# A change to a kernel

A Trainium2 kernel in Tile for eight cores. Each change is traced through the code before it is run; then its result is given, and at the end why.

## The inputs

From the reference program:

~~~python
kernel_name = 'mk_flamingo_gated_d1_seqx_r4_73050d'
~~~

The reference program's inputs, by name, type and shape, before any split over the cores:

~~~text
x: bfloat16 [8, 256, 512]
ctx_2048: bfloat16 [8, 256, 512]
g_xattn: bfloat16 [1]
g_ffn: bfloat16 [1]
L0_xattn_time_decay: bfloat16 [512]
L0_xattn_time_first: bfloat16 [512]
L0_ffn_Wg: bfloat16 [512, 4]
L0_ffn_bg: bfloat16 [4]
L0_ffn_W1: bfloat16 [4, 512, 2048]
L0_ffn_W2: bfloat16 [4, 2048, 512]
~~~

## The kernel

This version passes the check below.

~~~python
import ml_dtypes
import numpy as np
import concourse.bass as bass
from concourse import mybir
from concourse.libnrt import PhysicalAddress, get_dma_mask_from_physical, logical_to_physical_core_id
BF = mybir.dt.bfloat16
F32 = mybir.dt.float32
F16 = mybir.dt.float16
A = mybir.AluOpType
AF = mybir.ActivationFunctionType
GROUP = [list(range(8))]
EPS = 1e-5
CAP = 512
PASSES = 3
WARM0 = 14
SCALE = 1024.0
STEPS = [SCALE * 128.0 ** -(k + 1) for k in range(PASSES)]
MARK = 1024.0
CAPX = 40.0
def input_shard_spec():
    core = ("core_a", "core_b", "hbm")
    expert = ("core_a", "core_b")
    return {
        "x": (core, None, None),
        "ctx_2048": (core, None, None),
        "L0_ffn_W1": (expert, None, None),
        "L0_ffn_W2": (expert, None, None),
    }
def _consts():
    p = np.arange(128)
    f = np.zeros((128, 144), np.float32)
    f[:, 0:128] = np.eye(128)
    f[:, 128] = (p + 1) * STEPS[0]
    for q in range(4):
        f[:, 132 + q] = q * 128 + p
    f[:, 136:144] = [1 - (c % 2) * 256 for c in range(8)]
    b = np.full((128, 384), 1.0 / 512, np.float32)
    b[:, 0:128] = np.eye(128)
    b[:, 128:256] = -np.eye(128)
    h = np.zeros((128, 1536), np.float32)
    h[:, 0:128] = np.eye(128)
    h[:, 128:256] = (p[:, None] < p[None, :]).astype(np.float32) - 1.0 + MARK * np.eye(128)
    h[:, 256:384] = 1.0
    h[:, 384:640] = np.arange(1, 257) + MARK
    for k in range(PASSES):
        h[:, 640 + 128 * k : 768 + 128 * k] = STEPS[k]
        h[:, 1024 + 128 * k : 1152 + 128 * k] = (p + 1) * STEPS[k]
    s1 = np.zeros((32, 16, 128), np.float32)
    for j in range(16):
        s1[2 * j : 2 * j + 2, j] = 1.0
    s2 = np.zeros((32, 8, 2, 128), np.float32)
    for i in range(8):
        s2[i, i, 0] = 1.0
        s2[8 + i, i, 1] = 1.0
    sl = np.concatenate([s1.reshape(32, -1), s2.reshape(32, -1)], axis=1)
    return f, b.astype(ml_dtypes.bfloat16), h.astype(np.float16), sl.astype(np.float16)
def kernel(tc, ins, outs):
    nc = tc.nc
    x, ctx, out = ins["x"], ins["ctx_2048"], outs[0]
    W1, W2 = ins["L0_ffn_W1"], ins["L0_ffn_W2"]
    pid = nc.vector.partition_id()
    exp_id = nc.vector.snap(pid // 2)
    cf_np, cb_np, ch_np, sel_np = _consts()
    with tc.sbuf_pool(name="sb", bufs=1) as sb, tc.sbuf_pool(name="wk", bufs=2) as wk, tc.psum_pool(name="ps", bufs=1) as ps:
        count = [0]
        def bank(i, dt=F32, n=1):
            count[0] += 1
            return ps.tile([128, n * (512 if dt == F32 else 1024)], dt, name=f"bank{i}_{count[0]}", offset=i * 2048)
        def t(shape, dt, name):
            return sb.tile(shape, dt, name=name)
        V, S, P, T = nc.vector, nc.scalar, nc.gpsimd, nc.tensor
        S.preload_act_table_set("natural_log_exp_and_others")
        zz = t([128, 256], BF, "zz")
        V.memset(zz[:], 0.0)
        xb = t([128, 2, 512], BF, "xb")
        for a in range(2):
            nc.sync.dma_start(out=xb[:, a], in_=x[0][a * 128 : (a + 1) * 128])
        cf = t([128, 144], F32, "cf")
        nc.sync.dma_start(out=cf[:], in_=nc.inline_tensor(cf_np, name="cf_const")[:])
        cb = t([128, 384], BF, "cb")
        nc.sync.dma_start(out=cb[:], in_=nc.inline_tensor(cb_np, name="cb_const")[:])
        tdu = t([128, 2, 4], BF, "tdu")
        nc.sync.dma_start(out=tdu[:, 0], in_=ins["L0_xattn_time_decay"][:].rearrange("(p c) -> p c", c=4))
        nc.sync.dma_start(out=tdu[:, 1], in_=ins["L0_xattn_time_first"][:].rearrange("(p c) -> p c", c=4))
        wg = t([128, 4, 4], BF, "wg")
        nc.scalar.dma_start(out=wg[:], in_=ins["L0_ffn_Wg"][:].rearrange("(p c) e -> p c e", c=4))
        vb = t([128, 2, 512], BF, "vb")
        nc.scalar.dma_start(out=vb[:], in_=ctx[0].rearrange("(a p) f -> p a f", p=128))
        gb = t([128, 8], BF, "gb")
        P.dma_start(out=gb[:, 0:1], in_=ins["g_xattn"][:].partition_broadcast(128))
        P.dma_start(out=gb[:, 1:2], in_=ins["g_ffn"][:].partition_broadcast(128))
        P.dma_start(out=gb[:, 2:6], in_=ins["L0_ffn_bg"][:].partition_broadcast(128))
        ch = t([128, 1536], F16, "ch")
        nc.sync.dma_start(out=ch[:], in_=nc.inline_tensor(ch_np, name="ch_const")[:])
        sel = t([32, 4096], F16, "sel")
        nc.sync.dma_start(out=sel[:], in_=nc.inline_tensor(sel_np, name="sel_const")[:])
        w1 = t([128, 4, 2048], BF, "w1")
        w1v = W1[0].rearrange("(d p) h -> p d h", p=128)
        for h in range(2):
            nc.sync.dma_start(out=w1[:, :, h * 1024 : (h + 1) * 1024], in_=w1v[:, :, h * 1024 : (h + 1) * 1024])
        w2 = t([128, 16, 512], BF, "w2")
        w2v = W2[0].rearrange("(h p) d -> p h d", p=128)
        for h in range(2):
            nc.sync.dma_start(out=w2[:, h * 8 : (h + 1) * 8], in_=w2v[:, h * 8 : (h + 1) * 8])
        I32 = cf[:, 0:128]
        slotid = cf[:, 132:136]
        Ibf, nIbf, cb512 = cb[:, 0:128], cb[:, 128:256], cb[:, 256:384]
        Ih, Umark, ones, iota1 = ch[:, 0:128], ch[:, 128:256], ch[:, 256:384], ch[:, 384:640]
        stepm = [ch[:, 640 + 128 * k : 768 + 128 * k] for k in range(PASSES)]
        stepr = [ch[0:1, 1024 + 128 * k : 1152 + 128 * k] for k in range(PASSES)]
        sel1 = sel[:, 0:2048].rearrange("k (j m) -> k j m", j=16)
        sel2 = sel[:, 2048:4096].rearrange("k (i r m) -> k i r m", i=8, r=2)
        F = [t([128, 7, 256], BF, f"F{i}") for i in range(4)]
        epsc = t([128, 1], F32, "epsc")
        V.memset(epsc[:], EPS)
        ccap = t([128, 1], F32, "ccap")
        V.memset(ccap[:], CAPX)
        l8 = t([128, 2, 8], F32, "l8")
        V.memset(l8[:], -1e30)
        PP = t([128, 4, 257], BF, "PP")
        V.memset(PP[:, :, 0:1], -1e30)
        AA = t([128, 4, 257], F32, "AA")
        V.memset(AA[:, :, 0:1], 0.0)
        BB = t([128, 4, 257], F32, "BB")
        V.memset(BB[:, :, 0:1], 0.0)
        wg5 = t([128, 4, 5], F32, "wg5")
        V.memset(wg5[:, :, 4:5], 1.0 / 512)
        o512 = t([128, 128], F32, "o512")
        V.memset(o512[:], 1.0 / 512)
        order = {mybir.EngineType.DVE, mybir.EngineType.Activation, mybir.EngineType.PE}
        with tc.manual_schedule(engines=order):
            st1 = t([128, 2, 6], F32, "st1")
            mv1 = t([128, 2, 2], F32, "mv1")
            rs1 = t([128, 2], F32, "rs1")
            nm1 = t([128, 1], F32, "nm1")
            kf = t([128, 2, 512], F32, "kf")
            def rstd(a):
                S.activation(out=rs1[:, a : a + 1], in_=mv1[:, a, 1:2], func=AF.Ln, bias=epsc[:], scale=1.0)
                S.activation(out=rs1[:, a : a + 1], in_=rs1[:, a : a + 1], func=AF.Exp, scale=-0.5)
            for a in range(2):
                V.bn_stats(out=st1[:, a], in_=xb[:, a])
                V.bn_aggr(out=mv1[:, a], in_=st1[:, a])
                rstd(a)
            V.scalar_tensor_tensor(out=nm1[:], in0=mv1[:, 0, 0:1], scalar=-1.0, in1=rs1[:, 0:1], op0=A.mult, op1=A.mult)
            S.activation(out=kf[:, 0], in_=xb[:, 0], func=AF.Identity, scale=rs1[:, 0:1], bias=nm1[:])
            V.tensor_scalar(out=kf[:, 1], in0=xb[:, 1], scalar1=mv1[:, 1, 0:1], scalar2=rs1[:, 1:2], op0=A.subtract, op1=A.mult)
            wdec = t([128, 4], F32, "wdec")
            S.activation(out=wdec[:], in_=tdu[:, 0], func=AF.Exp)
            V.tensor_scalar(out=wdec[:], in0=wdec[:], scalar1=-1.0, scalar2=None, op0=A.mult)
            ucap = t([128, 4], F32, "ucap")
            V.tensor_scalar(out=ucap[:], in0=tdu[:, 1], scalar1=-1.0, scalar2=CAPX, op0=A.mult, op1=A.add)
            warmb = bank(7)
            def warm(n, dst):
                for _ in range(n):
                    T.matmul(dst, zz[:, 0:128], zz[:], start=True, stop=True)
            warm(WARM0, warmb[:, 0:256])
            kps = {}
            xps, vps = bank(2, BF), bank(3, BF)
            vT = t([128, 4, 256], BF, "vT")
            def tr_k(dst, c, start, stop):
                for a in range(2):
                    T.matmul(dst[:, a * 128 : (a + 1) * 128], kf[:, a, c:512:4], I32, start=start and a == 0, stop=stop and a == 1, is_transpose=True)
            for c in range(4):
                for a in range(2):
                    T.transpose(xps[:, c * 256 + a * 128 : c * 256 + a * 128 + 128], xb[:, a, c:512:4], Ibf)
            for c in range(4):
                for a in range(2):
                    T.transpose(vps[:, c * 256 + a * 128 : c * 256 + a * 128 + 128], vb[:, a, c:512:4], Ibf)
            tg = t([128, 2], F32, "tg")
            tgr = t([128, 2], F32, "tgr")
            bgf = t([128, 4], F32, "bgf")
            base = t([128, 1], F32, "base")
            sw = t([128, 4], F32, "sw")
            x2T = t([128, 4, 256], F32, "x2T")
            sq = t([128, 4, 256], F32, "sq")
            W = [dict() for _ in range(4)]
            def w_(c, nm):
                W[c][nm] = wk.tile([128, 256], F32, name=f"{nm}{c}", tag=nm)
                return W[c][nm]
            def kscan(c):
                kps[c] = bank(c % 2)
                tr_k(kps[c][:, 0:256], c, True, True)
                V.tensor_tensor_scan(out=PP[:, c, 1:257], data0=wdec[:, c : c + 1].to_broadcast([128, 256]), data1=kps[c][:, 0:256], initial=-1e30, op0=A.add, op1=A.max)
            def diffs(c):
                pprev, pcur = PP[:, c, 0:256], PP[:, c, 1:257]
                dz, zb = bank(4 + c % 2), bank(6 + c % 2)
                W[c]["dz"], W[c]["zb"] = dz, zb
                tr_k(dz[:, 0:256], c, True, False)
                tr_k(dz[:, 256:512], c, False, False)
                T.matmul(dz[:, 256:512], nIbf, pcur, start=False, stop=False)
                T.matmul(dz[:, 0:256], nIbf, pprev, start=False, stop=True)
                T.matmul(zb[:, 0:256], Ibf, pprev, start=True, stop=False)
                T.matmul(zb[:, 0:256], nIbf, pcur, start=False, stop=True)
            def copyv(c):
                S.copy(out=vT[:, c], in_=vps[:, c * 256 : (c + 1) * 256])
            def exps(c):
                dz, zb = W[c]["dz"], W[c]["zb"]
                e1, e2, ed, cl = (w_(c, n) for n in ("ea", "eb", "ed", "cl"))
                S.activation(out=e2[:], in_=dz[:, 256:512], func=AF.Exp)
                S.activation(out=e1[:], in_=zb[:, 0:256], func=AF.Exp, bias=wdec[:, c : c + 1])
                S.activation(out=cl[:], in_=dz[:, 0:256], func=AF.Relu, bias=ucap[:, c : c + 1], scale=-1.0)
                S.activation(out=ed[:], in_=cl[:], func=AF.Exp, bias=ccap[:], scale=-1.0)
            def evs(c):
                ev, num = w_(c, "ev"), w_(c, "num")
                P.tensor_tensor(out=ev[:], in0=W[c]["eb"][:], in1=vT[:, c], op=A.mult)
                P.tensor_tensor(out=num[:], in0=W[c]["ed"][:], in1=vT[:, c], op=A.mult)
            def scans(c):
                V.tensor_tensor_scan(out=BB[:, c, 1:257], data0=W[c]["ea"][:], data1=W[c]["eb"][:], initial=0.0, op0=A.mult, op1=A.add)
                V.tensor_tensor_scan(out=AA[:, c, 1:257], data0=W[c]["ea"][:], data1=W[c]["ev"][:], initial=0.0, op0=A.mult, op1=A.add)
            def dens(c, eng):
                den = w_(c, "den")
                eng.tensor_tensor(out=den[:], in0=W[c]["ed"][:], in1=BB[:, c, 0:256], op=A.add)
            def recs(c):
                ln, ri, den = w_(c, "ln"), w_(c, "ri"), W[c]["den"]
                S.activation(out=ln[:], in_=den[:], func=AF.Ln)
                S.activation(out=ri[:], in_=ln[:], func=AF.Exp, scale=-1.0)
            def fin(c):
                num = W[c]["num"]
                V.tensor_tensor(out=num[:], in0=num[:], in1=AA[:, c, 0:256], op=A.add)
                V.tensor_tensor(out=num[:], in0=num[:], in1=W[c]["ri"][:], op=A.mult)
                V.scalar_tensor_tensor(out=x2T[:, c], in0=num[:], scalar=tg[:, 0:1], in1=xps[:, c * 256 : (c + 1) * 256], op0=A.mult, op1=A.add)
            def stat(c):
                if c == 3:
                    S.activation(out=sq[:, c], in_=x2T[:, c], func=AF.Square)
                else:
                    P.tensor_tensor(out=sq[:, c], in0=x2T[:, c], in1=x2T[:, c], op=A.mult)
            def rpsx(c):
                for a in range(2):
                    T.matmul(rps[:, a * 8 : a * 8 + 5], x2T[:, c, a * 128 : (a + 1) * 128], wg5[:, c], start=(c == 0 and a == 0), stop=False)
            def rpsq(c):
                for a in range(2):
                    T.matmul(rps[:, a * 8 + 5 : a * 8 + 6], sq[:, c, a * 128 : (a + 1) * 128], o512[:, 0:1], start=False, stop=(c == 3 and a == 1))
            for c in range(4):
                copyv(c)
            statb = bank(3)
            rps = statb[:, 64:128]
            kscan(0)
            kscan(1)
            for c in range(4):
                T.matmul(statb[:, 0:4], cb512, wg[:, c], start=(c == 0), stop=(c == 3))
            diffs(0)
            exps(0)
            evs(0)
            diffs(1)
            V.tensor_copy(bgf[:], gb[:, 2:6])
            V.tensor_copy(sw[:], statb[:, 0:4])
            V.tensor_tensor(out=wg5[:, :, 0:4], in0=wg[:], in1=sw[:].unsqueeze(1).to_broadcast([128, 4, 4]), op=A.subtract)
            V.tensor_copy(base[:], cf[:, 136:144][:, bass.ds(pid, 1)])
            V.tensor_scalar(out=tg[:], in0=gb[:, 0:2], scalar1=2.0, scalar2=60.0, op0=A.mult, op1=A.min)
            V.tensor_scalar(out=tg[:], in0=tg[:], scalar1=-60.0, scalar2=None, op0=A.max)
            S.activation(out=tg[:], in_=tg[:], func=AF.Exp)
            scans(0)
            kscan(2)
            exps(1)
            evs(1)
            dens(0, P)
            recs(0)
            V.tensor_scalar(out=tg[:], in0=tg[:], scalar1=1.0, scalar2=None, op0=A.add)
            V.reciprocal(out=tgr[:], in_=tg[:])
            V.tensor_scalar(out=tg[:], in0=tgr[:], scalar1=-2.0, scalar2=1.0, op0=A.mult, op1=A.add)
            diffs(2)
            scans(1)
            kscan(3)
            fin(0)
            exps(2)
            evs(2)
            dens(1, P)
            recs(1)
            stat(0)
            scans(2)
            diffs(3)
            exps(3)
            evs(3)
            dens(2, P)
            recs(2)
            fin(1)
            stat(1)
            scans(3)
            dens(3, V)
            recs(3)
            fin(2)
            stat(2)
            fin(3)
            stat(3)
            wm = bank(6)
            xnp = [bank(0), bank(1)]
            def xtr(c):
                for a in range(2):
                    T.transpose(xnp[a][:, c:512:4], x2T[:, c, a * 128 : (a + 1) * 128], I32)
            warm(6, wm[:, 0:256])
            rpsx(0)
            xtr(0)
            rpsq(0)
            warm(11, wm[:, 0:256])
            rpsx(1)
            xtr(1)
            rpsq(1)
            warm(11, wm[:, 0:256])
            rpsx(2)
            xtr(2)
            rpsq(2)
            rpsx(3)
            rpsq(3)
            xtr(3)
            warm(30, wm[:, 0:256])
            rv = rps[:, 0:16].rearrange("p (a k) -> p a k", a=2)
            musq = t([128, 2], F32, "musq")
            S.activation(out=musq[:], in_=rv[:, :, 4], func=AF.Square)
            rs2 = t([128, 2], F32, "rs2")
            for a in range(2):
                V.tensor_scalar(out=rs2[:, a : a + 1], in0=rv[:, a, 5:6], scalar1=musq[:, a : a + 1], scalar2=0.0, op0=A.subtract, op1=A.max)
            S.activation(out=rs2[:], in_=rs2[:], func=AF.Ln, bias=epsc[:], scale=1.0)
            S.activation(out=rs2[:], in_=rs2[:], func=AF.Exp, scale=-0.5)
            for a in range(2):
                V.scalar_tensor_tensor(out=l8[:, a, 0:4], in0=rv[:, a, 0:4], scalar=rs2[:, a : a + 1], in1=bgf[:], op0=A.mult, op1=A.add)
            m8 = t([128, 2, 8], F32, "m8")
            for a in range(2):
                V.max(out=m8[:, a], in_=l8[:, a])
            D = t([128, 2, 5], F32, "D")
            V.tensor_tensor(out=D[:, :, 4:5], in0=m8[:, :, 1:2], in1=m8[:, :, 0:1], op=A.subtract)
            V.tensor_tensor(out=D[:, :, 0:4], in0=l8[:, :, 0:4], in1=m8[:, :, 0:1].to_broadcast([128, 2, 4]), op=A.subtract)
            nmu = t([128, 2], F32, "nmu")
            V.tensor_scalar(out=nmu[:], in0=rv[:, :, 4], scalar1=-1.0, scalar2=None, op0=A.mult)
            E = t([128, 2, 5], F32, "E")
            S.activation(out=E[:], in_=D[:], func=AF.Exp)
            M = t([128, 2, 4], F32, "M")
            M1 = t([128, 2, 4], F32, "M1")
            V.tensor_tensor(out=M[:], in0=l8[:, :, 0:4], in1=m8[:, :, 1:2].to_broadcast([128, 2, 4]), op=A.is_ge)
            V.tensor_scalar(out=M1[:], in0=M[:], scalar1=-1.0, scalar2=None, op0=A.add)
            dn = t([128, 2, 1], F32, "dn")
            V.tensor_scalar(out=dn[:], in0=E[:, :, 4:5], scalar1=1.0, scalar2=1.0 / SCALE, op0=A.add, op1=A.mult)
            V.tensor_tensor(out=M[:], in0=M[:], in1=E[:, :, 0:4], op=A.mult)
            V.reciprocal(out=dn[:], in_=dn[:])
            sc = t([128, 2, 4], F32, "sc")
            for a in range(2):
                V.scalar_tensor_tensor(out=sc[:, a], in0=M[:, a], scalar=dn[:, a], in1=M1[:, a], op0=A.mult, op1=A.add)
            sall = t([128, 8, 2, 4], F32, "sall")
            with tc.collective(replica_groups=GROUP, shared_outs=[sall[:]], sems=1) as cc:
                cc.remote_dma_broadcast_einops(sall[:], sc[:], remote_sem=cc.sems[0], repeat="R p a e -> S p R a e")
                cc.wait_inc(cc.sems[0], 16, acquire=[sall[:]])
            x2 = t([128, 2, 512], F32, "x2")
            xn = t([128, 2, 512], BF, "xn")
            nmr = t([128, 2], F32, "nmr")
            V.tensor_tensor(out=nmr[:], in0=nmu[:], in1=rs2[:], op=A.mult)
            for a in range(2):
                S.activation(out=xn[:, a], in_=xnp[a][:], func=AF.Identity, scale=rs2[:, a : a + 1], bias=nmr[:, a : a + 1])
            for a in range(2):
                S.copy(out=x2[:, a], in_=xnp[a][:])
            xall = t([128, 8, 2, 512], BF, "xall")
            with tc.collective(replica_groups=GROUP, shared_outs=[xall[:]], sems=1) as cc:
                cc.remote_dma_broadcast_einops(xall[:], xn[:], remote_sem=cc.sems[0], repeat="R p a f -> S p R a f")
                cc.wait_inc(cc.sems[0], 16, acquire=[xall[:]])
            so = sall[:, :, :, bass.ds(exp_id, 1)].rearrange("p r a o -> p r (a o)")
            pc = t([128, 8, 2, 2], F16, "pc")
            V.tensor_copy(pc[:, :, :, 0], so)
            V.tensor_tensor(out=pc[:, :, :, 1], in0=so, in1=pc[:, :, :, 0], op=A.subtract)
            pps = bank(2, F16)
            T.transpose(pps[0:32, 0:128], pc[:].rearrange("p r a k -> p (r a k)"), Ih)
            prow = t([32, 128], F16, "prow")
            V.tensor_copy(prow[:], pps[0:32, 0:128])
            rows = [bank(4, F32, 2), bank(6, F32, 2)]
            for j in range(16):
                T.matmul(rows[j // 8][:, (j % 8) * 128 : (j % 8) * 128 + 128], sel1[:, j], prow[:], start=True, stop=True)
            thr = cf[:, 128:129]
            tha = thr
            inds = []
            tbt = bank(3)
            wps = bank(0)
            scrD = t([128, 1024], BF, "scrD")
            scrA = t([128, 1024], BF, "scrA")
            for k in range(PASSES):
                cD = t([128, 1], F32, f"cD{k}")
                cA = t([128, 1], F32, f"cA{k}")
                V.tensor_scalar(out=scrD[:], in0=rows[0][:], scalar1=thr, scalar2=None, op0=A.is_ge, op1=A.add, accum_out=cD[:])
                S.activation(out=scrA[:], in_=rows[1][:], func=AF.Sign, bias=tha, scale=-1.0, accum_out=cA[:])
                ind = t([128, 1], F16, f"ind{k}")
                V.tensor_scalar(out=ind[:], in0=cD[:], scalar1=2.0, scalar2=cA[:], op0=A.mult, op1=A.is_ge)
                inds.append(ind)
                tb = tbt[:, k : k + 1]
                warm(10, wps[:, 0:256])
                last = k + 1 == PASSES
                if not last:
                    T.matmul(tb, stepr[k + 1], ones[0:1, 0:1], start=True, stop=False)
                for i in range(k + 1):
                    T.matmul(tb, stepm[i], inds[i][:], start=(last and i == 0), stop=(i == k))
                thr = tb
                if not last:
                    thb = t([128, 1], F32, f"thb{k}")
                    S.copy(out=thb[:], in_=tb)
                    tha = thb[:]
            S.activation(out=scrA[0:1, 0:1], in_=scrA[0:1, 0:1], func=AF.Gelu)
            mask = t([128, 16], F16, "mask")
            V.tensor_scalar(out=mask[:].rearrange("p (r a) -> p r a", a=2), in0=so, scalar1=thr, scalar2=None, op0=A.is_ge)
            warm(3, wps[:, 0:256])
            sps = bank(2)
            T.matmul(sps[:, 0:16], ones, mask[:], start=True, stop=True)
            T.matmul(sps[:, 16:32], Umark, mask[:], start=True, stop=True)
            warm(6, wps[:, 0:256])
            cum = t([128, 16], F32, "cum")
            V.tensor_tensor_scan(out=cum[:], data0=ones[:, 0:16], data1=sps[:, 0:16], initial=0.0, op0=A.mult, op1=A.add)
            val = t([128, 16], F32, "val")
            V.scalar_tensor_tensor(out=val[:], in0=cum[:], scalar=base[:], in1=sps[:, 16:32], op0=A.add, op1=A.add)
            vg = t([128, 16], F32, "vg")
            V.tensor_tensor(out=vg[:], in0=cum[:], in1=sps[:, 16:32], op=A.add)
            vall = t([128, 8, 8, 2], F32, "vall")
            with tc.collective(replica_groups=GROUP, shared_outs=[vall[:]], sems=1) as cc:
                cc.remote_dma_broadcast_einops(vall[:].rearrange("p r c a -> p r (c a)"), vg[:], remote_sem=cc.sems[0], repeat="R p f -> S p R f")
                cc.wait_inc(cc.sems[0], 16, acquire=[vall[:]])
            tps = [bank(4), bank(5)]
            ohs = []
            for j in range(16):
                oh = sb.tile([128, 256], BF, name=f"oh{j}")
                V.tensor_scalar(out=oh[:], in0=iota1, scalar1=val[:, j : j + 1], scalar2=None, op0=A.is_equal)
                ohs.append(oh)
            def disp(j):
                for dt in range(4):
                    T.matmul(tps[dt // 2][:, dt % 2 * 256 : dt % 2 * 256 + 256], xall[:, j // 2, j % 2, dt * 128 : (dt + 1) * 128], ohs[j][:], start=(j == 0 and dt % 2 == 0), stop=(j == 15 and dt % 2 == 1))
            for j in range(12):
                disp(j)
            tgs = t([128, 1], F32, "tgs")
            V.tensor_scalar(out=tgs[:], in0=tg[:, 1:2], scalar1=1.0 / SCALE, scalar2=None, op0=A.mult)
            pc2 = t([128, 2, 4, 2], F16, "pc2")
            V.tensor_scalar(out=pc2[:, 1], in0=sc[:].rearrange("p a e -> p e a"), scalar1=tgs[:], scalar2=None, op0=A.mult)
            V.tensor_scalar(out=pc2[:, 0], in0=vall[:, 0:8:2, bass.ds(pid, 1), :].rearrange("p e o a -> p e (o a)"), scalar1=-MARK, scalar2=None, op0=A.add)
            p2ps = bank(6, F16)
            T.transpose(p2ps[0:16, 0:128], pc2[:].rearrange("p k e a -> p (k e a)"), Ih)
            prow2 = t([16, 128], F16, "prow2")
            V.tensor_copy(prow2[:], p2ps[0:16, 0:128])
            for j in range(12, 16):
                disp(j)
            tok = [t([128, 2, 256], BF, f"tok{i}") for i in range(2)]
            S.copy(out=tok[0][:].rearrange("p c f -> p (c f)"), in_=tps[0][:])
            V.tensor_copy(tok[1][:].rearrange("p c f -> p (c f)"), tps[1][:])
            idr = t([128, 4, 256], F32, "idr")
            wr = t([128, 4, 256], F32, "wr")
            def crow(r, dst):
                rp = bank(0, F32, 2)
                for i in range(8):
                    T.matmul(rp[:, i * 128 : (i + 1) * 128], sel2[0:16, i, r], prow2[:], start=True, stop=True)
                V.tensor_copy(dst[:].rearrange("p e f -> p (e f)"), rp[:])
            C = []
            hT = t([128, 16, 256], BF, "hT")
            yps = {}
            def mm2(c, ht):
                for q in range(2):
                    T.matmul(yps[c][:, q * 128 : (q + 1) * 128], hT[:, ht, q * 128 : (q + 1) * 128], w2[:, ht, c * 128 : (c + 1) * 128], start=(ht == 0 and q == 0), stop=(ht == 15 and q == 1))
            for ht in range(16):
                hp = bank((2, 3, 6)[ht % 3])
                for dt in range(4):
                    T.matmul(hp[:, 0:256], w1[:, dt, ht * 128 : (ht + 1) * 128], tok[dt // 2][:, dt % 2], start=(dt == 0), stop=(dt == 3))
                S.activation(out=hT[:, ht], in_=hp[:, 0:256], func=AF.Gelu)
                if ht == 2:
                    yps[0] = bank(4)
                if ht >= 2:
                    mm2(0, ht - 2)
                if ht == 3:
                    crow(0, idr)
                if ht == 6:
                    crow(1, wr)
                    for e in range(4):
                        for q in range(4):
                            ct = sb.tile([128, 256], BF, name=f"C{e}_{q}")
                            V.scalar_tensor_tensor(out=ct[:], in0=idr[:, e], scalar=slotid[:, q : q + 1], in1=wr[:, e], op0=A.is_equal, op1=A.mult)
                            C.append(ct)
            mm2(0, 14)
            mm2(0, 15)
            Y = [t([128, 8, 2, 128], BF, f"Y{c}") for c in range(4)]
        order = order | {mybir.EngineType.Pool}
        with tc.manual_schedule(engines=order):
            with tc.collective(replica_groups=GROUP, shared_outs=[y[:] for y in Y], sems=4) as cc:
                for c in range(4):
                    if c:
                        yps[c] = bank((4, 5, 0, 1)[c])
                        for ht in range(16):
                            mm2(c, ht)
                    ysb = t([128, 2, 128], BF, f"ysb{c}")
                    S.copy(out=ysb[:].rearrange("p q f -> p (q f)"), in_=yps[c][:, 0:256])
                    cc.remote_dma_broadcast_einops(Y[c][:], ysb[:], remote_sem=cc.sems[c], repeat="R p q f -> S p R q f")
                    cc.wait_inc(cc.sems[c], 16, acquire=[Y[c][:]])
            fos = []
            ov = out.rearrange("b (a p) f -> p b a f", p=128)
            ops = [bank(b) for b in (2, 3, 6, 7)]
            with tc.collective(replica_groups=GROUP, shared_outs=[f[:] for f in F], sems=8, stream="fin") as cc:
                for h in range(2):
                    for c in (2 * h, 2 * h + 1):
                        for a in range(2):
                            o = ops[2 * h + a][:, (c % 2) * 128 : (c % 2) * 128 + 128]
                            for e in range(4):
                                for q in range(4):
                                    T.matmul(o, C[e * 4 + q][:, a * 128 : (a + 1) * 128], Y[c][:, 2 * e + q // 2, q % 2], start=(c % 2 == 0 and e == 0 and q == 0), stop=(c % 2 == 1 and e == 3 and q == 3))
                    for a in range(2):
                        i = 2 * h + a
                        fo = t([128, 256], BF, f"fo{i}")
                        fos.append(fo)
                        V.tensor_tensor(out=fo[:], in0=ops[i][:, 0:256], in1=x2[:, a, h * 256 : (h + 1) * 256], op=A.add)
                        for arm in tc.SwitchCoreId([mybir.EngineType.Pool, mybir.EngineType.SP], n=128):
                            r = arm.logical % 8
                            p0 = logical_to_physical_core_id(arm.logical - r, arm.node_id_4, trn_type="TRN2")
                            if r:
                                pa = PhysicalAddress.from_phys(p0)
                                cc.remote_dma(F[i][:, r - 1], fo[:], remote_sem=cc.sems[i], pid=pa.pnc, routing_id=pa.rid, dma_engine_mask=get_dma_mask_from_physical(arm.pa.phys, p0), local_sem=cc.sems[4 + i])
                                if i == 3:
                                    for k in range(4):
                                        cc.wait_inc(cc.sems[4 + k], bin(get_dma_mask_from_physical(arm.pa.phys, p0)).count("1"), acquire_for_writing=[fos[k][:]], block_collective=True)
                            else:
                                if i == 0:
                                    cc.wait_entry_barrier(synchronizes=[F[0][:]])
                                n = sum(bin(get_dma_mask_from_physical(logical_to_physical_core_id(arm.logical + k, arm.node_id_4, trn_type="TRN2"), p0)).count("1") for k in range(1, 8))
                                cc.wait_inc(cc.sems[i], n, acquire=[F[i][:]])
                                nc.sync.dma_start(out=ov[:, 0, a, h * 256 : (h + 1) * 256], in_=fo[:])
                                nc.sync.dma_start(out=ov[:, 1:8, a, h * 256 : (h + 1) * 256], in_=F[i][:])
~~~

## The check

Each version is built for the chip and then run in the instruction-level simulator with its race detector on. The run must end, and the outputs must be finite and agree with the reference within bounds. A version can fail by a data race, a semaphore race, a deadlock, NaN or inf, wrong values, a read of memory that it has not written, or a refusal by the build. The simulator fills memory that was never written with NaN and refuses most reads of bytes that still belong to an earlier tile. Tile gives a tile its slot at its first write; tiles of one tag take their slots in the order in which the code first writes them, while other ready work may be reordered; a deadlock over slots is found when the kernel is built. The race detector takes semaphore waits and drains, with what follows from them, as order. Queue order serves between TensorE's matmuls and transposes, except in the row-tile case below; on another engine it does not order a compute instruction's write after an earlier compute instruction's read, whatever the distance. It also counts as data races, when nothing orders them, two engines on one PSUM bank and 32-partition quadrant, reads included; two matmuls from different row tiles of one tiling mode into one bank and quadrant; and two Pool instructions in which different Q7 cores both read or both write the same 16 partitions, the cores being counted from each operand's start partition. A wait on an engine's compute instruction covers its earlier compute instructions. Most reads of SBUF or PSUM bytes last written under another tensor's name are refused, padding included.

## Change 1, to the kernel above

~~~diff
--- before.py
+++ after.py
@@ -163,9 +163,6 @@
             for c in range(4):
                 for a in range(2):
                     T.transpose(xps[:, c * 256 + a * 128 : c * 256 + a * 128 + 128], xb[:, a, c:512:4], Ibf)
-            for c in range(4):
-                for a in range(2):
-                    T.transpose(vps[:, c * 256 + a * 128 : c * 256 + a * 128 + 128], vb[:, a, c:512:4], Ibf)
             tg = t([128, 2], F32, "tg")
             tgr = t([128, 2], F32, "tgr")
             bgf = t([128, 4], F32, "bgf")
@@ -177,9 +174,10 @@
             def w_(c, nm):
                 W[c][nm] = wk.tile([128, 256], F32, name=f"{nm}{c}", tag=nm)
                 return W[c][nm]
-            def kscan(c):
+            def ktr(c):
                 kps[c] = bank(c % 2)
                 tr_k(kps[c][:, 0:256], c, True, True)
+            def pscan(c):
                 V.tensor_tensor_scan(out=PP[:, c, 1:257], data0=wdec[:, c : c + 1].to_broadcast([128, 256]), data1=kps[c][:, 0:256], initial=-1e30, op0=A.add, op1=A.max)
             def diffs(c):
                 pprev, pcur = PP[:, c, 0:256], PP[:, c, 1:257]
@@ -207,16 +205,19 @@
             def scans(c):
                 V.tensor_tensor_scan(out=BB[:, c, 1:257], data0=W[c]["ea"][:], data1=W[c]["eb"][:], initial=0.0, op0=A.mult, op1=A.add)
                 V.tensor_tensor_scan(out=AA[:, c, 1:257], data0=W[c]["ea"][:], data1=W[c]["ev"][:], initial=0.0, op0=A.mult, op1=A.add)
-            def dens(c, eng):
-                den = w_(c, "den")
-                eng.tensor_tensor(out=den[:], in0=W[c]["ed"][:], in1=BB[:, c, 0:256], op=A.add)
+            def den(c):
+                d = W[c]["zb"][:, 256:512]
+                T.matmul(d, I32, W[c]["ed"][:], start=True, stop=False)
+                T.matmul(d, I32, BB[:, c, 0:256], start=False, stop=True)
+            def nadd(c, eng):
+                num = W[c]["num"]
+                eng.tensor_tensor(out=num[:], in0=num[:], in1=AA[:, c, 0:256], op=A.add)
             def recs(c):
-                ln, ri, den = w_(c, "ln"), w_(c, "ri"), W[c]["den"]
-                S.activation(out=ln[:], in_=den[:], func=AF.Ln)
+                ln, ri = w_(c, "ln"), w_(c, "ri")
+                S.activation(out=ln[:], in_=W[c]["zb"][:, 256:512], func=AF.Ln)
                 S.activation(out=ri[:], in_=ln[:], func=AF.Exp, scale=-1.0)
             def fin(c):
                 num = W[c]["num"]
-                V.tensor_tensor(out=num[:], in0=num[:], in1=AA[:, c, 0:256], op=A.add)
                 V.tensor_tensor(out=num[:], in0=num[:], in1=W[c]["ri"][:], op=A.mult)
                 V.scalar_tensor_tensor(out=x2T[:, c], in0=num[:], scalar=tg[:, 0:1], in1=xps[:, c * 256 : (c + 1) * 256], op0=A.mult, op1=A.add)
             def stat(c):
@@ -230,72 +231,82 @@
             def rpsq(c):
                 for a in range(2):
                     T.matmul(rps[:, a * 8 + 5 : a * 8 + 6], sq[:, c, a * 128 : (a + 1) * 128], o512[:, 0:1], start=False, stop=(c == 3 and a == 1))
+            ktr(0)
+            ktr(1)
             for c in range(4):
-                copyv(c)
+                for a in range(2):
+                    T.transpose(vps[:, c * 256 + a * 128 : c * 256 + a * 128 + 128], vb[:, a, c:512:4], Ibf)
+            diffs(0)
+            ktr(2)
+            diffs(1)
             statb = bank(3)
             rps = statb[:, 64:128]
-            kscan(0)
-            kscan(1)
             for c in range(4):
                 T.matmul(statb[:, 0:4], cb512, wg[:, c], start=(c == 0), stop=(c == 3))
-            diffs(0)
+            pscan(0)
+            V.tensor_scalar(out=tg[:], in0=gb[:, 0:2], scalar1=2.0, scalar2=60.0, op0=A.mult, op1=A.min)
+            pscan(1)
+            V.tensor_scalar(out=tg[:], in0=tg[:], scalar1=-60.0, scalar2=None, op0=A.max)
+            copyv(0)
+            copyv(1)
+            S.activation(out=tg[:], in_=tg[:], func=AF.Exp)
             exps(0)
             evs(0)
-            diffs(1)
             V.tensor_copy(bgf[:], gb[:, 2:6])
-            V.tensor_copy(sw[:], statb[:, 0:4])
-            V.tensor_tensor(out=wg5[:, :, 0:4], in0=wg[:], in1=sw[:].unsqueeze(1).to_broadcast([128, 4, 4]), op=A.subtract)
             V.tensor_copy(base[:], cf[:, 136:144][:, bass.ds(pid, 1)])
-            V.tensor_scalar(out=tg[:], in0=gb[:, 0:2], scalar1=2.0, scalar2=60.0, op0=A.mult, op1=A.min)
-            V.tensor_scalar(out=tg[:], in0=tg[:], scalar1=-60.0, scalar2=None, op0=A.max)
-            S.activation(out=tg[:], in_=tg[:], func=AF.Exp)
-            scans(0)
-            kscan(2)
-            exps(1)
-            evs(1)
-            dens(0, P)
-            recs(0)
             V.tensor_scalar(out=tg[:], in0=tg[:], scalar1=1.0, scalar2=None, op0=A.add)
             V.reciprocal(out=tgr[:], in_=tg[:])
             V.tensor_scalar(out=tg[:], in0=tgr[:], scalar1=-2.0, scalar2=1.0, op0=A.mult, op1=A.add)
+            scans(0)
+            den(0)
+            ktr(3)
+            exps(1)
+            copyv(2)
+            copyv(3)
+            nadd(0, P)
+            evs(1)
+            pscan(2)
+            V.tensor_copy(sw[:], statb[:, 0:4])
+            V.tensor_tensor(out=wg5[:, :, 0:4], in0=wg[:], in1=sw[:].unsqueeze(1).to_broadcast([128, 4, 4]), op=A.subtract)
+            recs(0)
             diffs(2)
             scans(1)
-            kscan(3)
+            den(1)
+            exps(2)
+            nadd(1, P)
+            evs(2)
+            pscan(3)
             fin(0)
-            exps(2)
-            evs(2)
-            dens(1, P)
             recs(1)
+            diffs(3)
             stat(0)
             scans(2)
-            diffs(3)
+            den(2)
             exps(3)
+            nadd(2, P)
             evs(3)
-            dens(2, P)
+            fin(1)
             recs(2)
-            fin(1)
             stat(1)
             scans(3)
-            dens(3, V)
+            wm = bank(2)
+            xnp = [bank(0), bank(1)]
+            def xtr(c):
+                for a in range(2):
+                    T.transpose(xnp[a][:, c:512:4], x2T[:, c, a * 128 : (a + 1) * 128], I32)
+            rpsx(0)
+            xtr(0)
+            rpsq(0)
+            den(3)
+            rpsx(1)
+            xtr(1)
+            rpsq(1)
             recs(3)
+            nadd(3, V)
             fin(2)
             stat(2)
             fin(3)
             stat(3)
-            wm = bank(6)
-            xnp = [bank(0), bank(1)]
-            def xtr(c):
-                for a in range(2):
-                    T.transpose(xnp[a][:, c:512:4], x2T[:, c, a * 128 : (a + 1) * 128], I32)
-            warm(6, wm[:, 0:256])
-            rpsx(0)
-            xtr(0)
-            rpsq(0)
-            warm(11, wm[:, 0:256])
-            rpsx(1)
-            xtr(1)
-            rpsq(1)
-            warm(11, wm[:, 0:256])
             rpsx(2)
             xtr(2)
             rpsq(2)
@@ -365,6 +376,7 @@
             tha = thr
             inds = []
             tbt = bank(3)
+            tba = bank(1)
             wps = bank(0)
             scrD = t([128, 1024], BF, "scrD")
             scrA = t([128, 1024], BF, "scrA")
@@ -385,8 +397,12 @@
                     T.matmul(tb, stepm[i], inds[i][:], start=(last and i == 0), stop=(i == k))
                 thr = tb
                 if not last:
+                    ta = tba[:, k : k + 1]
+                    T.matmul(ta, stepr[k + 1], ones[0:1, 0:1], start=True, stop=False)
+                    for i in range(k + 1):
+                        T.matmul(ta, stepm[i], inds[i][:], start=False, stop=(i == k))
                     thb = t([128, 1], F32, f"thb{k}")
-                    S.copy(out=thb[:], in_=tb)
+                    S.copy(out=thb[:], in_=ta)
                     tha = thb[:]
             S.activation(out=scrA[0:1, 0:1], in_=scrA[0:1, 0:1], func=AF.Gelu)
             mask = t([128, 16], F16, "mask")
@@ -482,8 +498,8 @@
             ops = [bank(b) for b in (2, 3, 6, 7)]
             with tc.collective(replica_groups=GROUP, shared_outs=[f[:] for f in F], sems=8, stream="fin") as cc:
                 for h in range(2):
-                    for c in (2 * h, 2 * h + 1):
-                        for a in range(2):
+                    for c, a in [(2 * h + k % 2, k // 2) if h else (k // 2, k % 2) for k in range(4)]:
+                        if True:
                             o = ops[2 * h + a][:, (c % 2) * 128 : (c % 2) * 128 + 128]
                             for e in range(4):
                                 for q in range(4):
~~~

### Trace

1. Hunks in order.
 - The `vps` transposes (bank 3) leave their early place.
 - `kscan` is split into `ktr` (PE into bank c%2) and `pscan` (DVE, writes `PP[:, c, 1:257]`).
 - `dens` becomes `den`, two fp32 matmuls into `W[c]["zb"][:, 256:512]` (bank 6+c%2). Tag `den` disappears, `nadd` takes the add of `AA`, and `recs` reads `zb`.
 - The main sequence is reordered, `copyv` is spread out, `wm` moves from bank 6 to bank 2, and warm runs go.
 - `tba = bank(1)` gives the ScalarE threshold its own bank.
 - The last matmul loop changes its (c, a) order.

2. `den`, legality and accumulation. Both operands are fp32 in SBUF: `I32` [128,128], and `ed` [128,256] or `BB[:, c, 0:256]`. The output is 256 fp32 columns, bytes 1024..2047 of one bank. `start=True` on the first matmul clears the bank's bits and the second adds; per the Trainium skill's page on PSUM, only bits are cleared, not data. Could the clear spoil the open group in `zb[:, 0:256]`? That group ends with `stop=True` in `diffs(c)`, and `exps(c)`, which reads it, is coded before `den(c)` for every c. `ed` is at most exp(40), finite, so the zeros of the identity give no NaN of their own. This place is sound.

3. Bank reuse 6 and 7. `zb` of c=0 (bank 6) is last read by `recs(0)`; `diffs(2)` writes the next tile there and is coded directly after `recs(0)`. `zb` of c=1 (bank 7) is last read by `recs(1)`, coded before `diffs(3)`. On PE, `den(0)` precedes `diffs(2)` and `den(1)` precedes `diffs(3)`. `recs(0)` stands on ScalarE after `exps(1)`, which needs only `diffs(1)`. No cycle.

4. Bank 3. `statb` needs `vps` finished, and its last reader is `copyv(3)`, on ScalarE after `exps(1)`. The `statb` matmuls stand on PE after `diffs(1)`. Can PE block itself? `exps(1)` needs `diffs(1)`, already earlier on PE, and the second slots of tags `ea`, `eb`, `ed`, `cl`. `copyv(2)` and `copyv(3)` then need only the transposes. So `statb` waits late but no cycle arises here.

5. Bank 2. `xps` is read by `fin(0)`..`fin(3)`; `wm = bank(2)` is first written at `warm(30, ...)`, after `xtr(3)`, which already needs `x2T` of `fin(3)`. Closed.

6. Tag slots, bufs=2. `num2` in `evs(2)` needs `num0` free, and `num0` is last used in `fin(0)`, coded after `evs(2)`. Does this block? `evs` is on Pool, which is not in `order`. DVE's `fin(0)` follows `pscan(3)`, which needs `ktr(3)`; it uses `nadd(0, P)`, coded earlier, and `ri0`. None needs `num2`, so DVE frees the slot. `num3` against `fin(1)` goes likewise: `fin(1)` on DVE follows `scans(2)`, which needs `ev2`, not `num3`. `ed2` needs `den(0)`, earlier on PE. `ri2` needs `fin(0)` and `ri3` needs `fin(1)`, both coded earlier.

7. `nadd`. `num` is written in `evs(c)` and `AA` in `scans(c)`, both coded before `nadd(c, ...)` for c = 0, 1, 2 on Pool and 3 on DVE. `fin(c)` follows each. Pool touches only SBUF. The dependencies follow the code order.

8. The split of `kscan`, by hand. Earlier order: `kscan(0)`, `kscan(1)`, then `diffs(0)`; the write of `PP` precedes its read. New order: `ktr(0)`, `ktr(1)`, the eight `vps` transposes, `diffs(0)`, `ktr(2)`, `diffs(1)`, the `statb` matmuls, and only then `pscan(0)`, a `tg` line, `pscan(1)`. What does `diffs(0)` read? `pprev, pcur = PP[:, c, 0:256], PP[:, c, 1:257]`, in `T.matmul(dz[:, 256:512], nIbf, pcur, ...)` and three more matmuls. Who wrote those bytes by then? Only `V.memset(PP[:, :, 0:1], -1e30)`, which is column 0. Columns 1..256 come from `V.tensor_tensor_scan(out=PP[:, c, 1:257], ...)`, now inside `pscan(0)`, later in the code.

9. Does anything turn the order round? Dependencies are taken from the access history as the instructions are traced. With the read traced first, the pair becomes a write after a read: `pscan(0)` waits for `diffs(0)`, not the reverse. PE and DVE both keep code order in `manual_schedule`, and PE's `diffs(0)` has no other wait on DVE's scan. `PP` is a `bufs=1` tile named once, with no earlier writer of these columns. So `diffs(0)` reads 256 columns of `PP` never written, in all 128 partitions. `diffs(1)` does the same for `PP[:, 1, 1:257]`.

10. For c=2 and c=3 the order is right: `pscan(2)` precedes `diffs(2)` and `pscan(3)` precedes `diffs(3)`. The fault is confined to c = 0 and 1, but is met on every schedule, near the start.

11. Consequence. The simulator's fill is NaN; the matmul of `nIbf` with NaN columns would put NaN into `dz` and `zb`, then into `exps(0)`, the scans and `x2T`. The origin is the unwritten read, ahead of any NaN in an output.

12. Bank 4 and 5 order: `dz0` (bank 4) is read by `exps(0)` before `diffs(2)`; `dz1` likewise. Bank 0: `ktr(2)` writes bank 0 after `ktr(0)`'s tile, whose reader `pscan(0)` is coded after `ktr(2)`. `ktr(2)` must wait for `pscan(0)`, while `pscan(0)`, by the traced read of `PP`, waits only for `diffs(0)`, earlier on PE. `diffs(1)` follows `ktr(2)`, and `pscan(1)` waits for `diffs(1)`; `pscan(0)` precedes it on DVE. No cycle.

13. `tba`. Bank 1 held `xnp[1]`, last read by the `x2` copy, coded earlier. Column k gets a `start=True` matmul, then k+1 adds; clearing bits for k=1 leaves column 0's data. `crow` takes banks 0 and 1 afterwards. Sound.

14. Last loop. h=0 runs (0,0),(0,1),(1,0),(1,1); h=1 runs (2,0),(3,0),(2,1),(3,1). Each bank still sees `start` at even c, e=0, q=0 before its odd c. Same sums.

15. Weighing. Slots, banks and accumulation hold. The certain fault is the read of `PP[:, 0, 1:257]` by `diffs(0)` before `pscan(0)` is coded, on every schedule; NaN would be its sequel. The forecast is a failure by a read of never-written memory.

Verdict before the run: it reads memory that it has not written, or goes out of bounds (chance of passing: 4 in 100).

### Result

The version read memory that it had not written, or went out of bounds.

~~~text
concourse.bass_interp.WorkerFailure: Worker process crashed during simulation: 1 (exit code 1), 2 (exit code 1), 3 (exit code 1), 4 (exit code 1), 5 (exit code 1), 6 (exit code 1), 7 (exit code 1), 8 (exit code 1)
Worker 1 raised RuntimeError: Attempt to read data for sbuf tensor PP_146 (id: 25) accessed memory that's uninitialized
(The other workers' errors are in this exception's `raised`, and on stderr.)
~~~

## Trying a fix

Step 8 found this fault. The message's `PP_146` is the tile `PP`, whose columns 1..256 `diffs(0)` and `diffs(1)` read before `pscan(0)` and `pscan(1)` are coded. Each scan must precede its reader; moving the scans keeps every engine's new order, and `c` = 2 and 3 are already right.

~~~diff
--- before.py
+++ after.py
@@ -237,4 +237,7 @@
                 for a in range(2):
                     T.transpose(vps[:, c * 256 + a * 128 : c * 256 + a * 128 + 128], vb[:, a, c:512:4], Ibf)
+            pscan(0)
+            V.tensor_scalar(out=tg[:], in0=gb[:, 0:2], scalar1=2.0, scalar2=60.0, op0=A.mult, op1=A.min)
+            pscan(1)
             diffs(0)
             ktr(2)
@@ -244,7 +247,4 @@
             for c in range(4):
                 T.matmul(statb[:, 0:4], cb512, wg[:, c], start=(c == 0), stop=(c == 3))
-            pscan(0)
-            V.tensor_scalar(out=tg[:], in0=gb[:, 0:2], scalar1=2.0, scalar2=60.0, op0=A.mult, op1=A.min)
-            pscan(1)
             V.tensor_scalar(out=tg[:], in0=tg[:], scalar1=-60.0, scalar2=None, op0=A.max)
             copyv(0)
~~~

Both scans are now traced before the matmuls that read them, so `diffs(0)` and `diffs(1)` wait for written columns. The scans need only `ktr(0)`, `ktr(1)` and `wdec`, so no cycle appears. No tile or byte is added. `statb` still waits for `copyv(3)`, which needs only earlier PE work. A hidden second fault in the late slot releases or in the accumulation of `den` is the remaining risk, and looks small. Chance of passing: 85 in 100.

The patched version passed the check.

The pass confirms the cure: the scans now supply what the difference matmuls read, and every engine keeps the order of the change, so no part of it is given up. The outputs agreed within bounds; the patched version was not run on a chip. The forecast's "needs only earlier PE work" holds for what `copyv(3)` reads, but on ScalarE it also queues behind the `Exp` of `tg`, which waits for DVE.

## Why change 1 failed

The deciding rule is the check's refusal to read unwritten bytes; that Tile draws dependencies in traced order is why no wait made up for the misplaced call. Before the change, `kscan(0)` and `kscan(1)` held the scans and stood before `diffs(0)`. A chip would be harmed too (not run): the matmuls would take whatever SBUF held in place of the scan, giving wrong differences.

The trace in hindsight. The forecast was right, and steps 8 and 9 decided it. Step 10's limit to c = 0 and 1 is borne out: of the scans, the patched version moves only those two, with the `tg` line between them, and passes. One side remark is inexact: step 3, "`exps(1)`, which needs only `diffs(1)`"; `exps(1)` also reads `wdec`, `ucap` and `ccap`, all written earlier, so the finding stands. The failing run stopped at the read and could not test steps 2, 13 and 14 on accumulation and sums. The patched version leaves those lines as they were and passes, which agrees with them and with the slot and bank findings of steps 4 to 6. No second fault showed.

To carry over. When a helper that both fills a PSUM tile and scans it into SBUF is split in two, check that every consumer of the scan's output is still coded after the half that writes it: Tile takes a consumer coded first as a read that the later write must wait for.
